# A change to a kernel

A Trainium2 kernel in Tile for eight cores. Each change is traced through the code before it is run; then its result is given, and at the end why.

## The inputs

From the reference program:

~~~python
kernel_name = 'mk_macaron_d1_jaxref_r8_874bb7'
~~~

The reference program's inputs, by name, type and shape, before any split over the cores:

~~~text
L0_attn_x: bfloat16 [4, 512, 128]
L0_attn_attn_W: bfloat16 [128, 256]
L0_attn_attn_b: bfloat16 [256]
L0_attn_freq_W: bfloat16 [256, 64]
L0_attn_freq_b: bfloat16 [64]
L0_attn_out_W: bfloat16 [128, 128]
L0_attn_out_b: bfloat16 [128]
L0_attn_proj_W: bfloat16 [128, 128]
L0_attn_proj_b: bfloat16 [128]
L0_attn_identity: bfloat16 [128]
L0_ffn_norm_weight: bfloat16 [128]
L0_ffn_router_w: bfloat16 [8, 128]
L0_ffn_router_b: bfloat16 [8]
L0_ffn_fc1_w: bfloat16 [8, 512, 128]
L0_ffn_fc1_b: bfloat16 [8, 512]
L0_ffn_fc2_w: bfloat16 [8, 128, 512]
L0_ffn_fc2_b: bfloat16 [8, 128]
~~~

## The kernel

This version passes the check below. Lines that stand in the diff are not repeated here, as marked.

~~~python
# ... lines 1 to 3 stand in the diff
F32 = mybir.dt.float32
BF = mybir.dt.bfloat16
F16 = mybir.dt.float16
I32 = mybir.dt.int32
I16 = mybir.dt.int16
ALU = mybir.AluOpType
ACT = mybir.ActivationFunctionType
AX = mybir.AxisListType
ALL = [list(range(8))]
PASSES = 4
NT1 = 33.0
TURN = 65536.0
SCALE = TURN / (2.0 * math.pi)
MAGIC = 12582912.0
def input_shard_spec():
    e8 = ("core_a", "core_b", "hbm")
    return {
        "L0_attn_x": (("core_a", "core_b"), None, None),
        "L0_ffn_fc1_w": (e8, None, None),
        "L0_ffn_fc1_b": (e8, None),
        "L0_ffn_fc2_w": (e8, None, None),
        "L0_ffn_fc2_b": (e8, None),
    }
def kernel(tc, ins, outs):
# ... lines 28 to 37 stand in the diff
        def bcast(dst, src, pattern, stream, kind="repeat"):
            with tc.collective(replica_groups=ALL, shared_outs=[dst], sems=1, stream=stream) as cc:
                (recv,) = cc.sems
                inc = cc.remote_dma_broadcast_einops(dst, src, remote_sem=recv, **{kind: pattern})
                cc.wait_inc(recv, inc, acquire=[dst])
        def col(ap):
            return ap.rearrange("(p o) -> p o", o=1)
# ... lines 45 to 79 stand in the diff
        nc.sync.dma_start(out=bv[:], in_=ins["L0_attn_attn_b"][128:256].partition_broadcast(128))
        obr = T("obr", [128, 128], BF)
        nc.sync.dma_start(out=obr[:], in_=ins["L0_attn_out_b"][:].partition_broadcast(128))
        pw = T("pw", [128, 128], BF)
        nc.sync.dma_start(out=pw[:], in_=ins["L0_attn_proj_W"][:, :])
        pbr = T("pbr", [128, 128], BF)
        nc.sync.dma_start(out=pbr[:], in_=ins["L0_attn_proj_b"][:].partition_broadcast(128))
        idb = T("idb", [128, 128], BF)
        G_.memset(idb[:], 0.0)
        G_.affine_select(out=idb[:], in_=idb[:], compare_op=ALU.not_equal, fill=1.0,
                         base=0, pattern=[[-1, 128]], channel_multiplier=1)
        xid32 = T("xid32", [128, 129], F32)
        G_.memset(xid32[:], 0.0)
        G_.affine_select(out=xid32[:], in_=xid32[:], compare_op=ALU.not_equal, fill=1.0,
                         base=1, pattern=[[-1, 129]], channel_multiplier=1)
        id32 = xid32[:, 1:129]
        eps10 = T("eps10", [128, 1])
        V.memset(eps10[:], 1e-10)
        eps5 = T("eps5", [128, 1])
        V.memset(eps5[:], 1e-5)
# ... lines 100 to 105 stand in the diff
        class Banks:
            def __init__(self, name):
                self.pool = tc.psum_pool(name=name, bufs=1, reuse_waits="tile")
                self.ps = self.pool.__enter__()
            def r(self):
                return self.ps.tile([128, 512], F32, name="r", bufs=2)
            def tr(self, n=128):
                return self.r()[:, 0:n // 2].bitcast(BF)
            def one(self, name):
                return self.ps.tile([128, 512], F32, name=name)
            def close(self):
                self.pool.__exit__(None, None, None)
        B = Banks("psm")
        wrT = T("wrT", [128, 8])
        nwf = T("nwf", [128, 1])
        x0b = T("x0b", [128, 2, 128], BF)
        V.tensor_copy(x0b[:], xa[:].rearrange("p (k r) c -> p k r c", r=2)[:, :, bass.ds(par, 1), :]
                      .rearrange("p k o c -> p k (o c)"))
        def stats(tag, xin, mul, eps):
            st = T("st" + tag, [128, 2, 6])
            mv = T("mv" + tag, [128, 2, 2])
            bs = T("bs" + tag, [128, 2])
            rs = T("rs" + tag, [128, 2])
            for t in range(2):
                V.bn_stats(out=st[:, t, :], in_=xin[t])
            for t in range(2):
                V.bn_aggr(out=mv[:, t, :], in_=st[:, t, :])
# ... lines 133 to 192 stand in the diff
        G_.tensor_copy(nwf[:], nw[:])
        G_.tensor_copy(f1bf[:], f1b[:])
        for k in range(4):
            pt = B.tr()
            P.transpose(pt, f1w[:, k, :], idb[:])
# ... lines 198 to 204 stand in the diff
        G_.affine_select(out=gs[:], in_=gs[:], compare_op=ALU.is_ge, fill=0.0, base=3,
# ... lines 206 to 235 stand in the diff
        G_.memset(s16[:], 0.0)
        for q in range(3):
# ... lines 238 to 244 stand in the diff
                V.tensor_tensor(out=pk[:, q + 1, :], in0=pk[:, q, :], in1=pb[:, 16 * q:16 * q + 16], op=ALU.subtract)
# ... lines 246 to 252 stand in the diff
                P.matmul(pz[:, c * 128:(c + 1) * 128], lhsT=sel[:, c, :], rhs=zT[:], start=True, stop=True)
# ... lines 254 to 259 stand in the diff
                    return T("%s%d" % (name, it) + tag, [128, 1], dt)
                cnt = tl("cnt", dt=F16)
                V.tensor_scalar(out=junk[:], in0=pz[:], scalar1=thr[:, 0:1], scalar2=None, op0=ALU.is_ge,
                                op1=ALU.add, accum_out=cnt[:])
# ... lines 264 to 276 stand in the diff
                else:
                    n = tl("n")
                    V.tensor_scalar(out=jk[:], in0=pc, scalar1=256.0, scalar2=None, op0=ALU.is_ge,
                                    op1=ALU.add, accum_out=n[:])
                    if it < PASSES - 1:
                        thr = tl("thr")
                        V.scalar_tensor_tensor(out=thr[:], in0=n[:], scalar=w33[:, 0:1], in1=base[:],
                                               op0=ALU.mult, op1=ALU.add)
                    V.scalar_tensor_tensor(out=nlo[:], in0=n[:], scalar=w33[:, 0:1], in1=lo[:],
                                           op0=ALU.mult, op1=ALU.add)
                    if it < PASSES - 1:
                        V.tensor_scalar(out=nw33[:], in0=w33[:], scalar1=1.0 / NT1, scalar2=None, op0=ALU.mult)
                lo, w33 = nlo, nw33
                if it < PASSES - 2:
                    wn, base = tl("wn"), tl("base")
                    V.tensor_scalar(out=wn[:], in0=jf[:], scalar1=1.0 / NT1, scalar2=None, op0=ALU.mult)
                    V.scalar_tensor_tensor(out=base[:], in0=wn[:], scalar=w33[:, 0:1], in1=lo[:],
                                           op0=ALU.mult, op1=ALU.add)
# ... lines 295 to 308 stand in the diff
        wqf = T("wqf", [128, 128], BF)
        wmf = T("wmf", [128, 128], BF)
        bqf = T("bqf", [128, 128])
        brz = T("brz", [128, 128], BF)
        bru = T("bru", [128, 128], BF)
        brp = T("brp", [128, 128], BF)
# ... lines 315 to 324 stand in the diff
            pt = B.tr()
            P.transpose(pt, src, idb[:])
            S.copy(dst[:], pt)
        for lhs, dst in ((awT, wqf), (owT, wmf)):
            pm = B.r()[:, 0:128]
            P.matmul(pm, lhsT=lhs[:], rhs=wf2, start=True, stop=True)
# ... lines 331 to 337 stand in the diff
        pm = B.r()[:, 0:128]
# ... lines 339 to 350 stand in the diff
        for h in range(2):
            V.tensor_scalar(out=acc[:, h * 64:(h + 1) * 64], in0=pm[:, 0:64], scalar1=em[:, 0:1], scalar2=SCALE,
                            op0=ALU.mult, op1=ALU.mult)
        V.scalar_tensor_tensor(out=acc[:], in0=hib[:], scalar=em[:, 2:3], in1=acc[:], op0=ALU.mult, op1=ALU.add)
        V.scalar_tensor_tensor(out=acc[:], in0=lob[:], scalar=em[:, 3:4], in1=acc[:], op0=ALU.mult, op1=ALU.add)
        mcol = T("mcol", [128, 1])
        V.tensor_scalar(out=mcol[:], in0=em[:, 1:2], scalar1=MAGIC, scalar2=None, op0=ALU.mult)
        V.tensor_scalar(out=idr[:], in0=acc[:], scalar1=mcol[:, 0:1], scalar2=None, op0=ALU.add)
        shm = T("shm", [128, 128], BF)
# ... lines 360 to 368 stand in the diff
                for k in range(4):
                    ph = B.ps.tile([128, 1024], F32, name="ph", bufs=2)
                    for hf in range(2):
                        P.matmul(ph[:, hf * 512:(hf + 1) * 512], lhsT=f1T[:, k, :],
                                 rhs=xall[t][:, hf * 4:(hf + 1) * 4, :], start=True, stop=True)
                    last = S.activation(out=hT[:, k, :], in_=ph[:], func=ACT.Gelu, bias=f1bf[:, k:k + 1])
                hTs.append(hT)
            yr = []
            for t in range(2):
                hT = hTs[t]
                ye = T("ye%d" % t + tag, [128, 8, 128], BF)
                pys = [B.r()[:].rearrange("p (r f) -> p r f", r=4) for g in range(2)]
                for g in range(2):
                    P.matmul(pys[g], lhsT=on1, rhs=f2z[:], start=True, stop=False)
                for k in range(4):
                    for g in range(2):
                        for i in range(4):
                            r = 4 * g + i
                            P.matmul(pys[g][:, i, :], lhsT=hT[:, k, r * 128:(r + 1) * 128], rhs=f2T[:, k, :],
                                     start=False, stop=(k == 3 and i == 3))
                if t == 0:
# ... lines 390 to 402 stand in the diff
            cb = T("cb" + tag, [128, 2, 8], BF)
            V.tensor_tensor(out=cb[:], in0=ms[:], in1=p[:].rearrange("p e t -> p t e"), op=ALU.mult)
            dg = T("dg" + tag, [128, 2, 2, 128, 4], BF)
            rg = T("rg" + tag, [128, 2])
# ... lines 407 to 473 stand in the diff
        xt2 = [T("xt2%d" % t, [128, 128]) for t in range(2)]
        nxt = [None, None]
        def const(step, t):
            pf = pse.tile([128, 128], F32, name="pf%d" % t, bufs=2)[:]
            if step == 0:
                w = win0[:] if t == 0 else win[:, 128:256]
            else:
                sh = (1 - t) if step == 1 else 1 << (step - 2)
                w = win[:, 128 - sh:256 - sh]
            P.matmul(pf, lhsT=idr[:], rhs=w, start=True, stop=False)
            nxt[t] = pf
        yT = T("yT", [128, 2, 128], BF)
        with tc.manual_schedule(engines={ET.PE, ET.Activation, ET.DVE}):
            for t in range(2):
                const(0, t)
            for step in range(9):
                newU, newD = [None, None], [None, None]
                for t in range(2):
                    pf = nxt[t]
                    if step == 0:
                        P.matmul(pf, lhsT=half(ub0, t), rhs=idb[:], start=False, stop=False)
                        P.matmul(pf, lhsT=half(uap, t), rhs=(shm if t == 0 else idb)[:], start=False, stop=True)
                    else:
                        src, sh = (1 - t, 1 - t) if step == 1 else (t, 1 << (step - 2))
                        P.matmul(pf, lhsT=half(U[t], 1), rhs=D[t][:], start=False, stop=False)
                        P.matmul(pf[:, sh:128], lhsT=half(U[src], 0), rhs=D[src][:, 0:128 - sh], start=False, stop=True)
                    zz = pse.tile([128, 128], F32, name="zz%d" % t)[:]
# ... lines 501 to 506 stand in the diff
                    P.matmul(zz, lhsT=s[:], rhs=ow[:], start=False, stop=True)
                    pzz[t] = zz
                    if step < 8:
                        P.matmul(uu, lhsT=s[:], rhs=wmf[:], start=False, stop=True)
                        const(step + 1, t)
                        us = sb.tile([128, 2, 2, 64], BF, name="us%d" % t, bufs=2)
                        S.copy(us[:], uu.rearrange("p (a f) -> p a f", a=2).unsqueeze(2).to_broadcast([128, 2, 2, 64]))
# ... lines 514 to 520 stand in the diff
                    V.tensor_scalar(out=me[:], in0=m[:], scalar1=1e-6, scalar2=None, op0=ALU.add)
                    r = sb.tile([128, 1], F32, name="r%d" % t, bufs=2)
                    V.reciprocal(out=r[:], in_=me[:])
                    R[t] = r
                    if step < 8:
                        d = sb.tile([128, 128], BF, name="d%d" % t, bufs=2)
                        V.tensor_scalar(out=d[:], in0=idb[:], scalar1=r[:, 0:1], scalar2=None, op0=ALU.mult)
                        newD[t] = d
                    else:
                        yy = T("yy%d" % t, [128, 128], BF)
                        V.scalar_tensor_tensor(out=yy[:], in0=zz, scalar=r[:, 0:1], in1=vv[:, t, :],
                                               op0=ALU.mult, op1=ALU.mult)
                        pzz[t] = yy
                U, D = newU, newD
# ... lines 535 to 565 stand in the diff
            every = T("every%d" % t, [128, 8, 128], BF)
            bcast(every[:], x3[:, t, :], "R p f -> S p R f", "o%d" % t)
            ev = every[:].rearrange("p (b r) c -> p b (r c)", r=2)
            for h in range(2):
                (nc.sync if h else nc.scalar).dma_start(out=ov[:, 2 * h:2 * h + 2, t, :], in_=ev[:, 2 * h:2 * h + 2])
~~~

## The check

Each version is built for the chip and then run in the instruction-level simulator with its race detector on. The run must end, and the outputs must be finite and agree with the reference within bounds. A version can fail by a data race, a semaphore race, a deadlock, NaN or inf, wrong values, a read of memory that it has not written, or a refusal by the build. The simulator fills memory that was never written with NaN and refuses most reads of bytes that still belong to an earlier tile. Tile gives a tile its slot at its first write; tiles of one tag take their slots in the order in which the code first writes them, while other ready work may be reordered; a deadlock over slots is found when the kernel is built. The race detector takes semaphore waits and drains, with what follows from them, as order. Queue order serves between TensorE's matmuls and transposes, except in the row-tile case below; on another engine it does not order a compute instruction's write after an earlier compute instruction's read, whatever the distance. It also counts as data races, when nothing orders them, two engines on one PSUM bank and 32-partition quadrant, reads included; two matmuls from different row tiles of one tiling mode into one bank and quadrant; and two Pool instructions in which different Q7 cores both read or both write the same 16 partitions, the cores being counted from each operand's start partition. A wait on an engine's compute instruction covers its earlier compute instructions. Most reads of SBUF or PSUM bytes last written under another tensor's name are refused, padding included.

## Change 1, to the kernel above

~~~diff
--- before.py
+++ after.py
@@ -1,3 +1,4 @@
+import contextlib
 import math
 import concourse.bass as bass
 from concourse import mybir
@@ -28,10 +29,12 @@
     nc = tc.nc
     x = ins["L0_attn_x"]
     V, S, G_, P = nc.vector, nc.scalar, nc.gpsimd, nc.tensor
+    ET = mybir.EngineType
+    LNEXP = "natural_log_exp_and_others"
+    S.preload_act_table_set(LNEXP)
     vpid = V.partition_id()
     par = V.snap(vpid % 2)
     pair = V.snap(vpid // 2)
-    LNEXP = "natural_log_exp_and_others"
     with tc.sbuf_pool(name="sb", bufs=1) as sb:
         def T(name, shape, dt=F32):
             return sb.tile(shape, dt, name=name)
@@ -45,35 +48,33 @@
         xa = T("xa", [128, 4, 128], BF)
         nc.sync.dma_start(out=xa[:], in_=x[0].rearrange("(p r) c -> p r c", r=4))
         wr8 = T("wr8", [8, 128], BF)
-        S.dma_start(out=wr8[:], in_=ins["L0_ffn_router_w"][:, :])
+        nc.sync.dma_start(out=wr8[:], in_=ins["L0_ffn_router_w"][:, :])
         nw8 = T("nw8", [8, 128], BF)
         nc.sync.dma_start(out=nw8[:], in_=ins["L0_ffn_norm_weight"][:].partition_broadcast(8))
         f1w = T("f1w", [128, 4, 128], BF)
-        S.dma_start(out=f1w[:], in_=ins["L0_ffn_fc1_w"][0].rearrange("(k p) h -> p k h", p=128))
+        S.dma_start(out=f1w[:], in_=ins["L0_ffn_fc1_w"][0].rearrange("(p k) h -> p k h", k=4))
         rb = T("rb", [128, 8], BF)
         nc.sync.dma_start(out=rb[:], in_=ins["L0_ffn_router_b"][:].partition_broadcast(128))
-        aw = T("aw", [128, 256], BF)
-        S.dma_start(out=aw[:], in_=ins["L0_attn_attn_W"][:, :])
         nw = T("nw", [128, 1], BF)
         nc.sync.dma_start(out=nw[:], in_=col(ins["L0_ffn_norm_weight"][:]))
-        ow = T("ow", [128, 128], BF)
-        S.dma_start(out=ow[:], in_=ins["L0_attn_out_W"][:, :])
+        f2w = T("f2w", [128, 512], BF)
+        S.dma_start(out=f2w[:], in_=ins["L0_ffn_fc2_w"][0])
+        aw = T("aw", [128, 256], BF)
+        nc.sync.dma_start(out=aw[:], in_=ins["L0_attn_attn_W"][:, :])
         f1b = T("f1b", [128, 4], BF)
-        nc.sync.dma_start(out=f1b[:], in_=ins["L0_ffn_fc1_b"][0].rearrange("(k p) -> p k", p=128))
-        S.preload_act_table_set(LNEXP)
+        nc.sync.dma_start(out=f1b[:], in_=ins["L0_ffn_fc1_b"][0].rearrange("(p k) -> p k", k=4))
         wf = T("wf", [128, 2, 64], BF)
         nc.sync.dma_start(out=wf[:], in_=ins["L0_attn_freq_W"][:, :].rearrange("(t c) f -> c t f", t=2))
-        f2w = T("f2w", [128, 4, 128], BF)
-        nc.sync.dma_start(out=f2w[:], in_=ins["L0_ffn_fc2_w"][0].rearrange("h (k f) -> h k f", k=4))
+        ow = T("ow", [128, 128], BF)
+        nc.sync.dma_start(out=ow[:], in_=ins["L0_attn_out_W"][:, :])
         bq = T("bq", [128, 1], BF)
         nc.sync.dma_start(out=bq[:], in_=col(ins["L0_attn_attn_b"][0:128]))
         obc = T("obc", [128, 1], BF)
         nc.sync.dma_start(out=obc[:], in_=col(ins["L0_attn_out_b"][:]))
         idc = T("idc", [128, 1], BF)
         nc.sync.dma_start(out=idc[:], in_=col(ins["L0_attn_identity"][:]))
-        fbr = T("fbr", [128, 128], BF)
-        nc.sync.dma_start(out=fbr[:, 0:64], in_=ins["L0_attn_freq_b"][:].partition_broadcast(128))
-        nc.sync.dma_start(out=fbr[:, 64:128], in_=ins["L0_attn_freq_b"][:].partition_broadcast(128))
+        fbr = T("fbr", [128, 64], BF)
+        nc.sync.dma_start(out=fbr[:], in_=ins["L0_attn_freq_b"][:].partition_broadcast(128))
         f2b = T("f2b", [128, 128], BF)
         nc.sync.dma_start(out=f2b[:], in_=ins["L0_ffn_fc2_b"][0].partition_broadcast(128))
         bv = T("bv", [128, 128], BF)
@@ -100,6 +101,28 @@
         ones = T("ones", [128, 260], BF)
         V.memset(ones[:], 1.0)
         on1 = ones[:, 0:128]
+        em = T("em", [128, 4])
+        V.memset(em[:], 0.0)
+        win = T("win", [128, 260], BF)
+        V.memset(win[:], 0.0)
+        for i in range(4):
+            V.memset(em[32 * i:32 * i + 1, i:i + 1], 1.0)
+            V.memset(win[32 * i:32 * i + 1, 0:(260 if i else 128)], 1.0)
+        i34 = T("i34", [128, 34])
+        V.memset(i34[:, 0:1], 0.0)
+        n = 1
+        while n < 34:
+            w = min(n, 34 - n)
+            V.tensor_scalar(out=i34[:, n:n + w], in0=i34[:, 0:w], scalar1=float(n), scalar2=None, op0=ALU.add)
+            n += w
+        q34 = T("q34", [128, 34])
+        V.tensor_scalar(out=q34[:], in0=i34[:], scalar1=-1.0, scalar2=32.0, op0=ALU.mult, op1=ALU.add)
+        r34 = T("r34", [128, 34])
+        V.tensor_scalar(out=r34[:], in0=q34[:], scalar1=21.0, scalar2=0.0, op0=ALU.subtract, op1=ALU.max)
+        V.scalar_tensor_tensor(out=r34[:], in0=r34[:], scalar=-0.7725, in1=r34[:], op0=ALU.mult, op1=ALU.mult)
+        V.scalar_tensor_tensor(out=q34[:], in0=q34[:], scalar=-0.25, in1=r34[:], op0=ALU.mult, op1=ALU.add)
+        e34 = T("e34", [128, 34])
+        S.activation(out=e34[:], in_=q34[:], func=ACT.Exp)
         wn8 = T("wn8", [8, 128])
         wsum = T("wsum", [8, 2])
         wc8 = T("wc8", [8, 128])
@@ -133,60 +156,86 @@
             S.activation(out=bs[:], in_=mv[:, :, 1], func=ACT.Ln, scale=mul, bias=eps[:, 0:1])
             S.activation(out=rs[:], in_=bs[:], func=ACT.Exp, scale=-0.5)
             return mv, rs
-        def front(tag, xin, mv, rs, xt, lbank, tbank):
+        def front(tag, xin, mv, rs, xt, lbank, tbank, early):
             pk = T("pk" + tag, [128, 4, 16])
-            G_.memset(pk[:, 3, :], 0.0)
+            V.memset(pk[:, 3, :], 0.0)
             src = lbank[:, 0:16].rearrange("p (t e) -> p t e", t=2)
-            for t in range(2):
-                P.matmul(src[:, t, :], lhsT=xt[t], rhs=wrT[:], start=True, stop=True)
+            xn = T("xn" + tag, [128, 2, 128], BF)
+            xall = [T("xall%d" % t + tag, [128, 8, 128], BF) for t in range(2)]
+            xTb = [T("xTb%d" % t + tag, [128, 128], BF) for t in range(2)]
+            pxn = [None, None]
+            def norm(t):
+                V.tensor_scalar(out=xn[:, t, :], in0=xin[t], scalar1=mv[:, t, 0:1],
+                                scalar2=rs[:, t:t + 1], op0=ALU.subtract, op1=ALU.mult)
+            def turn(t):
+                pxn[t] = tbank(t)
+                return P.transpose(pxn[t], xn[:, t, :], idb[:])
+            def send(t):
+                V.tensor_copy(xTb[t][:], pxn[t])
+                bcast(xall[t][:], xTb[t][:], "R p f -> S p R f", "x%d" % t)
+            def logits():
+                for t in range(2):
+                    l = P.matmul(src[:, t, :], lhsT=xt[t], rhs=wrT[:], start=True, stop=True)
+                return l
             lg = T("lg" + tag, [128, 2, 8])
+            nmx = T("nmx" + tag, [128, 2])
+            ex = T("ex" + tag, [128, 2, 8])
+            sm = T("sm" + tag, [128, 2])
+            rsm = T("rsm" + tag, [128, 2])
+            p = T("p" + tag, [128, 8, 2])
+            if early:
+                norm(0)
+                norm(1)
+                turn(0)
+                turn(1)
+                V.tensor_copy(wrT[:], pr)
+                send(0)
+                send(1)
+                lastp = logits()
+            else:
+                logits()
             for t in range(2):
                 V.scalar_tensor_tensor(out=lg[:, t, :], in0=src[:, t, :], scalar=rs[:, t:t + 1], in1=rb[:],
                                        op0=ALU.mult, op1=ALU.add)
-            nmx = T("nmx" + tag, [128, 2])
             V.tensor_reduce(out=nmx[:], in_=lg[:], axis=AX.X, op=ALU.max, negate=True)
-            ex = T("ex" + tag, [128, 2, 8])
-            for t in range(2):
-                S.activation(out=ex[:, t, :], in_=lg[:, t, :], func=ACT.Exp, bias=nmx[:, t:t + 1])
-            sm = T("sm" + tag, [128, 2])
+            if not early:
+                norm(0)
+                norm(1)
+                turn(0)
+                lastp = turn(1)
+            for t in range(2):
+                laste = S.activation(out=ex[:, t, :], in_=lg[:, t, :], func=ACT.Exp, bias=nmx[:, t:t + 1])
             V.tensor_reduce(out=sm[:], in_=ex[:], axis=AX.X, op=ALU.add)
-            rsm = T("rsm" + tag, [128, 2])
+            if not early:
+                send(0)
             V.reciprocal(out=rsm[:], in_=sm[:])
-            p = T("p" + tag, [128, 8, 2])
-            V.tensor_tensor(out=p[:].rearrange("p e t -> p t e"), in0=ex[:],
-                            in1=rsm[:].unsqueeze(2).to_broadcast([128, 2, 8]), op=ALU.mult)
+            lastv = V.tensor_tensor(out=p[:].rearrange("p e t -> p t e"), in0=ex[:],
+                                    in1=rsm[:].unsqueeze(2).to_broadcast([128, 2, 8]), op=ALU.mult)
             bcast(pk[:, 0, :].rearrange("p (r t) -> p r t", t=2), p[:], "R p S t -> S p R t", "z", "rearrange")
-            xn = T("xn" + tag, [128, 2, 128], BF)
-            for t in range(2):
-                V.tensor_scalar(out=xn[:, t, :], in0=xin[t], scalar1=mv[:, t, 0:1],
-                                scalar2=rs[:, t:t + 1], op0=ALU.subtract, op1=ALU.mult)
-            xall = []
-            for t in range(2):
-                pxn = tbank(t)
-                P.transpose(pxn, xn[:, t, :], idb[:])
-                xTb = T("xTb%d" % t + tag, [128, 128], BF)
-                V.tensor_copy(xTb[:], pxn)
-                xl = T("xall%d" % t + tag, [128, 8, 128], BF)
-                bcast(xl[:], xTb[:], "R p f -> S p R f", "x%d" % t)
-                xall.append(xl)
-            return p, pk, xall, ex
+            if not early:
+                send(1)
+            return p, pk, xall, ex, (lastv, laste, lastp)
         x0s = [x0b[:, t, :] for t in range(2)]
         xtA = T("xtA", [128, 256])
-        pxt = B.tr(256)
-        for t in range(2):
-            P.transpose(pxt[:, t * 128:(t + 1) * 128], x0s[t], idb[:])
-        S.copy(xtA[:], pxt)
-        mvA, rsA = stats("fA", x0s, 1.0 + 1e-5, eps10)
-        V.scalar_tensor_tensor(out=wn8[:], in0=wr8[:], scalar=1.0, in1=nw8[:], op0=ALU.mult, op1=ALU.mult,
-                               accum_out=wsum[:, 0:1])
-        V.tensor_scalar(out=wsum[:, 1:2], in0=wsum[:, 0:1], scalar1=1.0 / 128, scalar2=None, op0=ALU.mult)
-        V.tensor_scalar(out=wc8[:], in0=wn8[:], scalar1=wsum[:, 1:2], scalar2=None, op0=ALU.subtract)
-        pr = B.r()[:, 0:8]
-        P.transpose(pr, wc8[:], xid32[0:8, 1:9])
-        V.tensor_copy(wrT[:], pr)
-        pA, pkA, xallA, exA = front("A", x0s, mvA, rsA, [xtA[:, 0:128], xtA[:, 128:256]], B.r(), lambda t: B.tr())
+        with tc.manual_schedule(engines={ET.DVE, ET.PE, ET.Activation}):
+            pxt = B.tr(256)
+            for t in range(2):
+                P.transpose(pxt[:, t * 128:(t + 1) * 128], x0s[t], idb[:])
+            S.copy(xtA[:], pxt)
+            mvA, rsA = stats("fA", x0s, 1.0 + 1e-5, eps10)
+            V.scalar_tensor_tensor(out=wn8[:], in0=wr8[:], scalar=1.0, in1=nw8[:], op0=ALU.mult, op1=ALU.mult,
+                                   accum_out=wsum[:, 0:1])
+            V.tensor_scalar(out=wsum[:, 1:2], in0=wsum[:, 0:1], scalar1=1.0 / 128, scalar2=None, op0=ALU.mult)
+            V.tensor_scalar(out=wc8[:], in0=wn8[:], scalar1=wsum[:, 1:2], scalar2=None, op0=ALU.subtract)
+            pr = B.one("pz")[:, 0:8]
+            P.transpose(pr, wc8[:], xid32[0:8, 1:9])
+            pA, pkA, xallA, exA, lastsA = front("A", x0s, mvA, rsA, [xtA[:, 0:128], xtA[:, 128:256]], B.one("pc"),
+                                                lambda t: B.tr(), True)
+        after = contextlib.ExitStack()
+        for l in lastsA:
+            after.enter_context(tc.issue_after(l.ins))
         xfA = T("xfA", [128, 2, 128])
-        G_.tensor_copy(xfA[:], x0b[:])
+        V.tensor_copy(xfA[:], x0b[:])
         f1T = T("f1T", [128, 4, 128], BF)
         f2T = T("f2T", [128, 4, 128], BF)
         f1bf = T("f1bf", [128, 4])
@@ -198,7 +247,7 @@
             S.activation(out=f1T[:, k, :], in_=pt, func=ACT.Copy, scale=nwf[:, 0:1])
         for k in range(4):
             pt = B.tr()
-            P.transpose(pt, f2w[:, k, :], idb[:])
+            P.transpose(pt, f2w[:].rearrange("p (f k) -> p f k", k=4)[:, :, k], idb[:])
             V.tensor_copy(f2T[:, k, :], pt)
         gs = T("gs", [128, 32], F16)
         G_.memset(gs[:], 1.0)
@@ -206,30 +255,17 @@
                          pattern=[[4, 32]], channel_multiplier=-1)
         G_.affine_select(out=gs[:], in_=gs[:], compare_op=ALU.is_ge, fill=0.0, base=0,
                          pattern=[[-4, 32]], channel_multiplier=1)
-        i34 = T("i34", [128, 34], I32)
-        G_.iota(i34[:], pattern=[[1, 34]], base=0, channel_multiplier=0)
-        q34 = T("q34", [128, 34])
-        V.tensor_scalar(out=q34[:], in0=i34[:], scalar1=-1.0, scalar2=32.0, op0=ALU.mult, op1=ALU.add)
-        r34 = T("r34", [128, 34])
-        V.tensor_scalar(out=r34[:], in0=q34[:], scalar1=21.0, scalar2=0.0, op0=ALU.subtract, op1=ALU.max)
-        V.tensor_tensor(out=r34[:], in0=r34[:], in1=r34[:], op=ALU.mult)
-        V.tensor_scalar(out=r34[:], in0=r34[:], scalar1=-0.7725, scalar2=None, op0=ALU.mult)
-        V.scalar_tensor_tensor(out=q34[:], in0=q34[:], scalar=-0.25, in1=r34[:], op0=ALU.mult, op1=ALU.add)
-        e34 = T("e34", [128, 34])
-        S.activation(out=e34[:], in_=q34[:], func=ACT.Exp)
         d33 = T("d33", [128, 33])
         V.tensor_tensor(out=d33[:], in0=e34[:, 1:34], in1=e34[:, 0:33], op=ALU.subtract)
         dw = T("dw", [128, 32])
         V.tensor_tensor(out=dw[:], in0=d33[:, 1:33], in1=d33[:, 0:32], op=ALU.subtract)
-        V.tensor_scalar(out=dw[:], in0=dw[:], scalar1=1.001, scalar2=None, op0=ALU.mult)
+        V.tensor_scalar(out=dw[:], in0=dw[:], scalar1=1.001 / NT1, scalar2=None, op0=ALU.mult)
         jk = T("jk", [128, 34])
         tab0 = T("tab0", [128, 1])
         V.scalar_tensor_tensor(out=jk[:, 0:32], in0=gs[:], scalar=1.0, in1=e34[:, 1:33], op0=ALU.mult, op1=ALU.mult,
                                accum_out=tab0[:])
         jf = T("jf", [128, 1])
-        i33 = T("i33", [128, 34])
-        V.tensor_copy(i33[:], i34[:])
-        V.scalar_tensor_tensor(out=jk[:, 0:32], in0=gs[:], scalar=1.0, in1=i33[:, 1:33], op0=ALU.mult, op1=ALU.mult,
+        V.scalar_tensor_tensor(out=jk[:, 0:32], in0=gs[:], scalar=1.0, in1=i34[:, 1:33], op0=ALU.mult, op1=ALU.mult,
                                accum_out=jf[:])
         sel = T("sel", [128, 4, 128], BF)
         s16 = T("s16", [128, 4, 4], BF)
@@ -238,7 +274,7 @@
             G_.affine_select(out=s16[:], in_=s16[:], compare_op=ALU.not_equal, fill=1.0, base=-16 * q,
                              pattern=[[-1, 4], [-4, 4]], channel_multiplier=1)
         for c in range(4):
-            S.copy(sel[:, c, :].rearrange("p (j s) -> p j s", s=4), s16[:, c, :].unsqueeze(1).to_broadcast([128, 32, 4]))
+            V.tensor_copy(sel[:, c, :].rearrange("p (j s) -> p j s", s=4), s16[:, c, :].unsqueeze(1).to_broadcast([128, 32, 4]))
         def search(tag, pk):
             pb = pk[:].rearrange("p q i -> p (q i)").bitcast(BF).rearrange("p (n two) -> p n two", two=2)[:, :, 1]
             for q in range(2):
@@ -246,7 +282,7 @@
             pt = B.tr()[0:64]
             P.transpose(pt, pb, idb[:])
             zT = T("zT" + tag, [128, 128], BF)
-            G_.memset(zT[:], 0.0)
+            V.memset(zT[:], 0.0)
             V.tensor_copy(zT[0:64, :], pt)
             pz = B.one("pz")
             for c in range(4):
@@ -254,6 +290,7 @@
             pc = B.one("pc")[:, 0:32]
             junk = T("junk" + tag, [128, 512], BF)
             jk = T("jk" + tag, [128, 32])
+            jk2 = T("jk2" + tag, [128, 32])
             thr, lo, w33, base = tab0, None, None, None
             for it in range(PASSES):
                 def tl(name, dt=F32):
@@ -264,13 +301,10 @@
                 P.matmul(pc, lhsT=cnt[:].to_broadcast([128, 128]), rhs=gs[:], start=True, stop=True)
                 nw33, nlo = tl("w33"), tl("lo")
                 if it == 0:
-                    wd = tl("wd")
                     V.scalar_tensor_tensor(out=jk[:], in0=pc, scalar=256.0, in1=dw[:],
-                                           op0=ALU.is_ge, op1=ALU.mult, accum_out=wd[:])
-                    V.scalar_tensor_tensor(out=jk[:], in0=pc, scalar=256.0, in1=d33[:, 0:32],
+                                           op0=ALU.is_ge, op1=ALU.mult, accum_out=nw33[:])
+                    V.scalar_tensor_tensor(out=jk2[:], in0=pc, scalar=256.0, in1=d33[:, 0:32],
                                            op0=ALU.is_ge, op1=ALU.mult, accum_out=nlo[:])
-                    V.tensor_scalar(out=nw33[:], in0=wd[:], scalar1=1.2e-37, scalar2=1.0 / NT1,
-                                    op0=ALU.add, op1=ALU.mult)
                     thr = tl("thr")
                     V.scalar_tensor_tensor(out=thr[:], in0=jf[:], scalar=nw33[:, 0:1], in1=nlo[:],
                                            op0=ALU.mult, op1=ALU.add)
@@ -295,14 +329,6 @@
             thall = T("thall" + tag, [128, 8])
             bcast(thall[:].unsqueeze(2), lo[:], "R p f -> S p R f", "t")
             return thall
-        em = T("em", [128, 4])
-        V.tensor_copy(em[:], idb[:].rearrange("p (i k) -> p i k", k=32)[:, :, 0])
-        mo = T("mo", [128, 2])
-        V.tensor_reduce(out=mo[:, 0:1], in_=em[:, 1:4], axis=AX.X, op=ALU.add)
-        V.tensor_reduce(out=mo[:, 1:2], in_=em[:], axis=AX.X, op=ALU.add)
-        win = T("win", [128, 260], BF)
-        V.tensor_scalar(out=win[:, 128:260], in0=ones[:, 128:260], scalar1=mo[:, 0:1], scalar2=None, op0=ALU.mult)
-        V.tensor_scalar(out=win[:, 0:128], in0=on1, scalar1=mo[:, 1:2], scalar2=None, op0=ALU.mult)
         xid = T("xid", [128, 130], BF)
         V.memset(xid[:], 0.0)
         V.tensor_copy(xid[:, 1:129], idb[:])
@@ -315,10 +341,10 @@
         idr = T("idr", [128, 128], BF)
         awT = T("awT", [128, 128], BF)
         owT = T("owT", [128, 128], BF)
-        G_.tensor_scalar(out=brz[:], in0=obr[:], scalar1=em[:, 0:1], scalar2=None, op0=ALU.mult)
-        G_.tensor_scalar(out=brp[:], in0=pbr[:], scalar1=em[:, 0:1], scalar2=None, op0=ALU.mult)
+        V.tensor_scalar(out=brz[:], in0=obr[:], scalar1=em[:, 0:1], scalar2=None, op0=ALU.mult)
+        V.tensor_scalar(out=brp[:], in0=pbr[:], scalar1=em[:, 0:1], scalar2=None, op0=ALU.mult)
         f2z = T("f2z", [128, 4, 128], BF)
-        G_.tensor_scalar(out=f2z[:], in0=f2b[:].unsqueeze(1).to_broadcast([128, 4, 128]), scalar1=em[:, 0:1],
+        V.tensor_scalar(out=f2z[:], in0=f2b[:].unsqueeze(1).to_broadcast([128, 4, 128]), scalar1=em[:, 0:1],
                          scalar2=None, op0=ALU.mult)
         wf2 = wf[:].rearrange("c t f -> c (t f)")
         for src, dst in ((aw[:, 0:128], awT), (ow[:], owT)):
@@ -331,7 +357,7 @@
             S.mul(dst[:], pm, SCALE)
         rep = T("rep", [128, 3, 128], BF)
         for i, src in enumerate((bq, obc, idc)):
-            G_.tensor_copy(rep[:, i, :], src[:].to_broadcast([128, 128]))
+            V.tensor_copy(rep[:, i, :], src[:].to_broadcast([128, 128]))
         pm = B.r()[:, 0:128]
         P.matmul(pm, lhsT=rep[:, 0, :], rhs=wf2, start=True, stop=True)
         S.mul(bqf[:], pm, SCALE)
@@ -339,12 +365,12 @@
         P.matmul(pm, lhsT=rep[:, 1, :], rhs=wf2, start=True, stop=True)
         V.tensor_scalar(out=bru[:], in0=pm, scalar1=em[:, 0:1], scalar2=SCALE, op0=ALU.mult, op1=ALU.mult)
         tot = T("tot", [128, 128])
-        G_.tensor_scalar(out=tot[:], in0=fbr[:], scalar1=SCALE, scalar2=None, op0=ALU.mult)
-        G_.tensor_scalar(out=tot[:, 64:128], in0=tot[:, 64:128], scalar1=TURN / 4, scalar2=None, op0=ALU.add)
+        V.tensor_scalar(out=tot[:, 0:64], in0=fbr[:], scalar1=SCALE, scalar2=None, op0=ALU.mult)
+        V.tensor_scalar(out=tot[:, 64:128], in0=fbr[:], scalar1=SCALE, scalar2=TURN / 4, op0=ALU.mult, op1=ALU.add)
         hib = T("hib", [128, 128], BF)
-        G_.tensor_copy(hib[:], tot[:])
+        V.tensor_copy(hib[:], tot[:])
         lob = T("lob", [128, 128])
-        G_.tensor_tensor(out=lob[:], in0=tot[:], in1=hib[:], op=ALU.subtract)
+        V.tensor_tensor(out=lob[:], in0=tot[:], in1=hib[:], op=ALU.subtract)
         acc = T("acc", [128, 128])
         pm = B.r()[:, 0:128]
         P.matmul(pm[:, 0:64], lhsT=rep[:, 2, :], rhs=wf[:, 0, :], start=True, stop=True)
@@ -360,9 +386,11 @@
         V.tensor_copy(shm[:], xid[:, bass.ds(par, 128)])
         win0 = T("win0", [128, 128], BF)
         V.tensor_copy(win0[:], win[:, bass.ds(127 + par, 128)])
+        after.close()
         thallA = search("A", pkA)
         i8 = T("i8", [128, 128, 4], BF)
-        def experts(tag, xall):
+        V.tensor_copy(i8[:], idb[:].unsqueeze(2).to_broadcast([128, 128, 4]))
+        def experts(tag, xall, p, thall):
             hTs = []
             for t in range(2):
                 hT = T("hT%d" % t + tag, [128, 4, 1024], BF)
@@ -390,13 +418,15 @@
                     for g in range(4):
                         V.tensor_copy(ye[:, 2 * g:2 * g + 2, :], pys[g // 2][:, 2 * (g % 2):2 * (g % 2) + 2, :])
                 else:
-                    V.tensor_copy(ye[:, 0:4, :], pys[0])
+                    with tc.manual_schedule(engines={ET.DVE}):
+                        dg, rg = gates(tag, p, thall)
+                        V.tensor_copy(ye[:, 0:4, :], pys[0])
                     S.copy(ye[:, 4:8, :], pys[1])
                 y = T("yr%d" % t + tag, [128, 8, 128], BF)
                 bcast(y[:], ye[:], "R p S f -> S p R f", "y%d" % t, "rearrange")
                 yr.append(y)
-            return yr, last
-        def combine(tag, p, thall, yr, xin, xout):
+            return yr, dg, rg, last
+        def gates(tag, p, thall):
             ms = T("ms" + tag, [128, 2, 8])
             V.tensor_tensor(out=ms[:], in0=p[:].rearrange("p e t -> p t e"),
                             in1=thall[:].unsqueeze(1).to_broadcast([128, 2, 8]), op=ALU.is_ge)
@@ -407,67 +437,76 @@
             gsum = T("gsum" + tag, [128, 2])
             g2 = T("g2" + tag, [128, 2])
             for t in range(2):
-                po = B.r()[:, 0:128]
                 for h in range(2):
                     V.tensor_tensor(out=dg[:, t, h], in0=i8[:], in1=cb[:, t, 4 * h:4 * h + 4].unsqueeze(1).to_broadcast([128, 128, 4]),
                                     op=ALU.mult)
-                if t == 0:
-                    V.tensor_reduce(out=gsum[:], in_=cb[:], axis=AX.X, op=ALU.add)
-                    V.tensor_scalar(out=g2[:], in0=gsum[:], scalar1=1e-9, scalar2=2.0, op0=ALU.max, op1=ALU.mult)
-                    V.reciprocal(out=rg[:], in_=g2[:])
+            V.tensor_reduce(out=gsum[:], in_=cb[:], axis=AX.X, op=ALU.add)
+            V.tensor_scalar(out=g2[:], in0=gsum[:], scalar1=1e-9, scalar2=2.0, op0=ALU.max, op1=ALU.mult)
+            V.reciprocal(out=rg[:], in_=g2[:])
+            return dg, rg
+        def combine(dg, rg, yr, xin, xout):
+            for t in range(2):
+                po = B.r()[:, 0:128]
                 for e in range(8):
                     P.matmul(po, lhsT=dg[:, t, e // 4, :, e % 4], rhs=yr[t][:, e, :], start=(e == 0), stop=(e == 7))
                 V.scalar_tensor_tensor(out=xout[:, t, :], in0=po, scalar=rg[:, t:t + 1], in1=xin[t],
                                        op0=ALU.mult, op1=ALU.add)
         gdum = T("gdum", [128, 1])
         S.activation(out=gdum[:], in_=exA[:, 1, 0:1], func=ACT.Gelu)
-        yrA, lastA = experts("A", xallA)
-        G_.tensor_copy(i8[:], idb[:].unsqueeze(2).to_broadcast([128, 128, 4]))
+        yrA, dgA, rgA, lastA = experts("A", xallA, pA, thallA)
         with tc.issue_after(lastA.ins):
             S.preload_act_table_set(LNEXP)
         x1 = T("x1", [128, 2, 128])
-        combine("A", pA, thallA, yrA, [xfA[:, 0, :], xfA[:, 1, :]], x1)
-        x1s = [x1[:, t, :] for t in range(2)]
-        mv, rs = stats("a", x1s, 1.0, eps5)
-        sdum = T("sdum", [128, 1])
-        S.activation(out=sdum[:], in_=rs[:, 0:1], func=ACT.Sin, scale=1e-6)
         h1 = T("h1", [128, 2, 128], BF)
-        for t in range(2):
-            V.tensor_scalar(out=h1[:, t, :], in0=x1[:, t, :], scalar1=mv[:, t, 0:1], scalar2=None, op0=ALU.subtract)
         h1T = T("h1T", [128, 256], BF)
         ua0 = T("ua0", [128, 2, 64], BF)
         ub0 = T("ub0", [128, 2, 2, 64], BF)
         uall = T("uall", [128, 8, 128], BF)
         vv = T("vv", [128, 2, 128])
-        ph1 = B.tr(256)
-        for t in range(2):
-            P.transpose(ph1[:, t * 128:(t + 1) * 128], h1[:, t, :], idb[:])
-        V.tensor_copy(h1T[:], ph1)
-        puv = B.r()[:, 0:256].rearrange("p (t f) -> p t f", t=2)
-        for t in range(2):
-            P.matmul(puv[:, t, :], lhsT=h1T[:, t * 128:(t + 1) * 128], rhs=wqf[:], start=True, stop=True)
-        for t in range(2):
-            V.scalar_tensor_tensor(out=ua0[:, t, :], in0=puv[:, t, 0:64], scalar=rs[:, t:t + 1], in1=bqf[:, 0:64],
-                                   op0=ALU.mult, op1=ALU.add)
-        bcast(uall[:], ua0[:].rearrange("p t f -> p (t f)"), "R p f -> S p R f", "u")
-        for t in range(2):
-            V.scalar_tensor_tensor(out=ub0[:, t], in0=puv[:, t, 64:128].unsqueeze(1).to_broadcast([128, 2, 64]),
-                                   scalar=rs[:, t:t + 1], in1=bqf[:, 64:128].unsqueeze(1).to_broadcast([128, 2, 64]),
-                                   op0=ALU.mult, op1=ALU.add)
-        pv = B.one("pz")
-        for t in range(2):
-            P.matmul(pv[:, t * 128:(t + 1) * 128], lhsT=h1T[:, t * 128:(t + 1) * 128], rhs=aw[:, 128:256], start=True, stop=True)
-        for t in range(2):
-            V.scalar_tensor_tensor(out=vv[:, t, :], in0=pv[:, t * 128:(t + 1) * 128], scalar=rs[:, t:t + 1], in1=bv[:],
-                                   op0=ALU.mult, op1=ALU.add)
+        with tc.manual_schedule(engines={ET.PE, ET.DVE}):
+            combine(dgA, rgA, yrA, [xfA[:, 0, :], xfA[:, 1, :]], x1)
+            mv, rs = stats("a", [x1[:, t, :] for t in range(2)], 1.0, eps5)
+            for t in range(2):
+                V.tensor_scalar(out=h1[:, t, :], in0=x1[:, t, :], scalar1=mv[:, t, 0:1], scalar2=None, op0=ALU.subtract)
+            ph1 = B.tr(256)
+            for t in range(2):
+                P.transpose(ph1[:, t * 128:(t + 1) * 128], h1[:, t, :], idb[:])
+            V.tensor_copy(h1T[:], ph1)
+            puv = B.r()[:, 0:256].rearrange("p (t f) -> p t f", t=2)
+            for t in range(2):
+                P.matmul(puv[:, t, :], lhsT=h1T[:, t * 128:(t + 1) * 128], rhs=wqf[:], start=True, stop=True)
+            pv = B.one("pz")
+            for t in range(2):
+                P.matmul(pv[:, t * 128:(t + 1) * 128], lhsT=h1T[:, t * 128:(t + 1) * 128], rhs=aw[:, 128:256], start=True, stop=True)
+            for t in range(2):
+                V.scalar_tensor_tensor(out=ua0[:, t, :], in0=puv[:, t, 0:64], scalar=rs[:, t:t + 1], in1=bqf[:, 0:64],
+                                       op0=ALU.mult, op1=ALU.add)
+            bcast(uall[:], ua0[:].rearrange("p t f -> p (t f)"), "R p f -> S p R f", "u")
+            for t in range(2):
+                V.scalar_tensor_tensor(out=ub0[:, t], in0=puv[:, t, 64:128].unsqueeze(1).to_broadcast([128, 2, 64]),
+                                       scalar=rs[:, t:t + 1], in1=bqf[:, 64:128].unsqueeze(1).to_broadcast([128, 2, 64]),
+                                       op0=ALU.mult, op1=ALU.add)
+            for t in range(2):
+                V.scalar_tensor_tensor(out=vv[:, t, :], in0=pv[:, t * 128:(t + 1) * 128], scalar=rs[:, t:t + 1], in1=bv[:],
+                                       op0=ALU.mult, op1=ALU.add)
+        sdum = T("sdum", [128, 1])
+        S.activation(out=sdum[:], in_=rs[:, 0:1], func=ACT.Sin, scale=1e-6)
         B.close()
+        xd = T("xd", [128, 2, 128])
+        xl = T("xl", [128, 2, 128])
+        def upper(a, t):
+            return a[:, t, :].bitcast(BF).rearrange("p (n two) -> p n two", two=2)[:, :, 1]
+        if True:
+            for t in range(2):
+                G_.tensor_tensor(out=xd[:, t, :], in0=x1[:, t, :], in1=upper(x1, t), op=ALU.subtract)
+            for t in range(2):
+                G_.tensor_tensor(out=xl[:, t, :], in0=xd[:, t, :], in1=upper(xd, t), op=ALU.subtract)
         uap = T("uap", [128, 2, 2, 64], BF)
         upr = uall[:].rearrange("p (b r) (t f) -> p b (r t) f", r=2, t=2)
         V.tensor_copy(uap[:, 0], upr[:, bass.ds(pair, 1), bass.ds(3 - 3 * par, 1), :].rearrange("p a b f -> p (a b) f").to_broadcast([128, 2, 64]))
         V.tensor_copy(uap[:, 1], upr[:, bass.ds(pair, 1), bass.ds(2 - par, 1), :].rearrange("p a b f -> p (a b) f").to_broadcast([128, 2, 64]))
         def half(u, a):
             return u[:, a].rearrange("p d f -> p (d f)")
-        ET = mybir.EngineType
         pse_pool = tc.psum_pool(name="pse", bufs=1, reuse_waits="tile")
         pse = pse_pool.__enter__()
         U, D, R, pzz, ppx, ppt = ([None, None] for _ in range(6))
@@ -501,6 +540,9 @@
                     P.matmul(zz, lhsT=on1, rhs=brz[:], start=True, stop=False)
                     uu = pse.tile([128, 128], F32, name="uu%d" % t)[:]
                     P.matmul(uu, lhsT=on1, rhs=(bru if step < 8 else brp)[:], start=True, stop=False)
+                    if step == 8:
+                        for a in (x1, xd, xl):
+                            P.matmul(uu, lhsT=idb[:], rhs=upper(a, t), start=False, stop=False)
                     s = sb.tile([128, 128], BF, name="s%d" % t, bufs=2)
                     low = pf.bitcast(I16).rearrange("p (n two) -> p n two", two=2)[:, :, 0]
                     lsin = S.activation(out=s[:], in_=low, func=ACT.Sin, scale=2.0 * math.pi / TURN * (1.0 - 2e-7))
@@ -514,7 +556,6 @@
                         newU[t] = us
                     else:
                         ppx[t] = uu
-                        P.matmul(uu, lhsT=id32, rhs=x1[:, t, :], start=False, stop=False)
                     m = sb.tile([128, 1], F32, name="m%d" % t, bufs=2)
                     V.tensor_reduce(out=m[:], in_=zz, axis=AX.X, op=ALU.max, apply_absolute_value=True)
                     me = sb.tile([128, 1], F32, name="me%d" % t, bufs=2)
@@ -535,31 +576,35 @@
             S.preload_act_table_set(LNEXP)
             pyt = [None, None]
             for t in range(2):
-                pyt[t] = pse.tile([128, 128], F32, name="pf%d" % t, bufs=2)[:, 0:64].bitcast(BF)
                 ppt[t] = pse.tile([128, 128], F32, name="pf%d" % t, bufs=2)[:]
                 P.matmul(ppt[t], lhsT=brp[:], rhs=on1, start=True, stop=False)
-                P.matmul(ppt[t], lhsT=x1[:, t, :], rhs=id32, start=False, stop=False)
+                for a in (x1, xd, xl):
+                    P.matmul(ppt[t], lhsT=upper(a, t), rhs=idb[:], start=False, stop=False)
+                pyt[t] = pse.tile([128, 128], F32, name="pf%d" % t, bufs=2)[:, 0:64].bitcast(BF)
                 P.transpose(pyt[t], pzz[t][:], idb[:])
+            for t in range(2):
                 S.copy(yT[:, t, :], pyt[t])
                 P.matmul(ppx[t], lhsT=yT[:, t, :], rhs=pw[:], start=False, stop=True)
                 P.matmul(ppt[t], lhsT=pw[:], rhs=yT[:, t, :], start=False, stop=True)
             for t in range(2):
                 S.copy(xt2[t][:], ppt[t])
-        mvB, rsB = stats("fB", ppx, 1.0 + 1e-5, eps10)
-        pB, pkB, xallB, exB = front("B", ppx, mvB, rsB, [xt2[0][:], xt2[1][:]],
-                                    pse.tile([128, 128], F32, name="zz0"),
-                                    lambda t: pse.tile([128, 128], F32, name="pf%d" % t, bufs=2)[:, 0:64].bitcast(BF))
+            mvB, rsB = stats("fB", ppx, 1.0 + 1e-5, eps10)
+            pB, pkB, xallB, exB, lastsB = front("B", ppx, mvB, rsB, [xt2[0][:], xt2[1][:]],
+                                                pse.tile([128, 128], F32, name="zz0"),
+                                                lambda t: pse.tile([128, 128], F32, name="pf%d" % t, bufs=2)[:, 0:64].bitcast(BF),
+                                                False)
         x2 = T("x2", [128, 2, 128])
-        for t in range(2):
-            S.copy(x2[:, t, :], ppx[t])
+        with tc.issue_after(lastsB[1].ins):
+            for t in range(2):
+                S.copy(x2[:, t, :], ppx[t])
         gdum2 = T("gdum2", [128, 1])
         S.activation(out=gdum2[:], in_=exB[:, 1, 0:1], func=ACT.Gelu)
         pse_pool.__exit__(None, None, None)
         B = Banks("psn")
         thallB = search("B", pkB)
-        yrB, _ = experts("B", xallB)
+        yrB, dgB, rgB, _ = experts("B", xallB, pB, thallB)
         x3 = T("x3", [128, 2, 128], BF)
-        combine("B", pB, thallB, yrB, [x2[:, 0, :], x2[:, 1, :]], x3)
+        combine(dgB, rgB, yrB, [x2[:, 0, :], x2[:, 1, :]], x3)
         B.close()
         ov = outs[0].rearrange("b (p k r) c -> p b k (r c)", k=2, r=2)
         for t in range(2):
~~~

### Trace

**1. Hunks in order.**
- Imports, `ET`, `LNEXP`, preload: moved to the top.
- Loads: queues change. `f1w` and `f1b` are split "(p k)"; `f2w` becomes [128,512]; `fbr` becomes [128,64].
- `em`, `win`, `i34`, `q34`, `r34`, `e34`: rebuilt on VectorE, with one ACT Exp.
- `front`: reordered, with `early`. For A, the logits use bank "pc" and `pr` uses bank "pz", under `manual_schedule`, followed by `issue_after` on three instructions.
- `f2T`: strided transpose input.
- Search tables: `dw` absorbs 1/NT1, `wd` goes, `jk2` is new.
- Pool work moves to VectorE (`zT`, `brz`, `brp`, `f2z`, `rep`, `tot`, `hib`, `lob`, `i8`); the `sel` copies move there from ScalarE.
- `gates` is split from `combine` and runs inside `experts`.
- The region from combine A through the projections goes under a manual schedule.
- `xd`, `xl` and `upper` replace fp32 identity matmuls.
- Tail: `ppt`/`pyt` order changes, and front B moves into the manual block.

**2. Hidden-unit permutation.** Do fc1 and fc2 still agree? `f1w[p,k,:]` is hidden row 4p+k, and `f1b[p,k]` is bias 4p+k. `f2w[:].rearrange("p (f k) -> p f k", k=4)[:, :, k]` takes column 4f+k, so after the transpose partition f holds hidden 4f+k. All three use the same index, and the sum over hidden units does not depend on order. The transpose input is a bf16 stride along the free dimension, which dim 0 does not touch.

**3. `em` and `win`.** Old `em[p,i]` was `idb[p,32i]`, which is 1 at p=32i. New: zero, then a memset of one cell at partition 32i, with starts 0, 32, 64 and 96. Old `win[:,0:128]` was 1 on all four rows, and `win[:,128:260]` on rows 32, 64 and 96. New: `0:(260 if i else 128)`, the same set. The zero memset covers every other byte, so no byte is unwritten.

**4. `i34` by doubling.** n=1: column 1 is 0+1. n=2: columns 2 and 3 are columns 0 and 1 plus 2. n=16: columns 16..31. n=32: w=min(32,2)=2, columns 32 and 33. The source ends at w≤n, so source and destination never overlap. All 34 columns are written, now as F32, so `i33` is not needed. `r34` becomes (r·-0.7725)·r, as before. `e34` reads `q34` after its last write.

**5. Search seed.** Does dropping 1.2e-37 matter? Let J be the number of passing thresholds. `nw33` sums `dw`, which telescopes to (d33[J]-d33[0])·1.001/33. d33[0] is about exp(-85)=1.2e-37; d33[1] is about exp(-70), near 4e-31. For J≥1 the added term was below rounding. For J=0 the width is now 0, so `thr` stays at `nlo`=0, `lo` remains 0 and every p passes. That case needs fewer than 256 probabilities of an expert above 1.2e-37, which softmax over ordinary float logits does not give. The result is finite either way. `jk2` is only a second discarded output, [128,32] F32, written whole.

**6. Front A, order on the manual engines.**
- PE: two `pxt` transposes, `pr`, `turn(0)`, `turn(1)`, logits.
- ACT: `S.copy(xtA)`, Ln, Exp, then the two `ex`.
- DVE: stats, `wn8`, `wsum`, `wc8`, `pk` memset, norms, `wrT` copy, two `xTb` copies, `lg`, max, sum, reciprocal, `p`.

Is there a cycle? `pr` waits for `wc8`, which needs only loads. Norm waits for `rs`, which waits for the ACT copy, which waits for `pxt`. `turn` waits for norm. Logits wait for the `wrT` copy, which sits after the norms on DVE and needs only `pr`, earlier on PE. `lg` follows logits. Every edge points backwards in the written order, so there is no cycle.

**7. PSUM slots in A.** Tag "r" has two: `pxt` takes one, `pxn[0]` the other, and `pxn[1]` reuses `pxt`'s after `S.copy(xtA)`, earlier on ACT. "pz" and "pc" are one bank each, released by the `wrT` copy and the `lg` reads before search writes them. Banks: 2+1+1+2·2=8, as the geometry allows. The free variable `pr` is bound before `front("A")` and read only when `early`.

**8. `issue_after` stack.** `lastv` is on DVE, `laste` on ACT, `lastp` on PE; each block instruction gets an edge only to the one on its own engine. Does any of the three need something traced inside the block? They need `xtA`, `wrT`, `lg`, `nmx`, `ex` and `rsm`, all traced earlier. `after.close()` comes before `search("A")`, so no broadcast lies within the block. No cycle arises.

**9. Gates in `experts`.** At t=1 the DVE order is gates, then the `ye[:, 0:4]` copy. Gates wait for `thall`, whose broadcast depends on search alone, not on `ye` or y1. `i8` is written between search A and experts. `gates` is defined before the first call to `experts`. For t=1 the two "r" slots come from t=0's `pys`, drained by copies that precede the manual block. `dg` and `rg` are bound at t=1 before the return.

**10. Combine A through projections.** PE: `po` ×2, `ph1`, `puv`, `pv`. DVE: outputs, stats, `h1`, `h1T`, `ua0`, `ub0`, `vv`. `ph1` needs the first `po` read and `puv` needs the next slot freed; both reads are earlier on DVE. `pv` on "pz" only needs search's last read. ACT's Ln/Exp is free of the schedule, and of this region's work it depends only on `mv`.

**11. Three-term split.** `upper` takes the odd bf16 of each F32, a truncation. `xd` = x1 minus its upper part keeps at most 16 significant bits; `xl` = `xd` minus its upper part keeps at most 8, so `upper(xl)` is exact. Identity products in fp32 accumulation rebuild x1 to rounding. For `uu`, idbᵀ·x gives x; for `ppt`, lhsT=x with idb gives xᵀ. Operands are bf16 on both sides. Pool reads SBUF only and starts at partition 0, so each Q7 core keeps its own 16 partitions. The Trainium skill's Pool warning concerns partitions written by a different core; `xl` reading `xd` stays on the same core.

**12. Step 8 accumulation.** `uu` opens with `start=True` on `brp`, then three adds, and closes with `ppx` `stop=True`. Each pse tile owns a bank, 2+2+1+1+1+1=8, so by the PSUM page's `first_mm` rule no other group clears its bits.

**13. Tail slots.** Tag pf0: step 7 in slot 1, step 8 in slot 0. `ppt` is written first and takes slot 1; `pyt` takes slot 0 after step 8's Sin read. `turn` in front B then takes `pyt`'s slot, released by `S.copy(yT)`. That copy and the `xt2` copies precede `stats` on ACT and need only the transposes and matmuls before them on PE. Logits also need `xt2` and come before `turn`. "zz0" is released by the `yy` read. No cycle. `x2` copies wait behind `laste`, earlier on ACT.

**14. Broadcasts inside manual blocks.** Could x0, x1, z or u share a wait? The stream names differ within each front, and reuse in B comes after A's waits through data. How the builder places collective waits among manual engines is not printed, so it cannot be judged. Destinations are separate full tiles, except `pk[:,0]`, which is disjoint from the memset `pk[:,3]`.

**15. Small moves.** `tot` gets both halves from the 64-column `fbr`, so no column is left unwritten. `zT`, `sel`, `rep` and `f2z` are legal VectorE SBUF operations, tracked by the scheduler.

**16. Weighing.** No fault was found. The riskiest new access is the slot chain in front B under the manual schedule, closed by `S.copy(yT[:, t, :], pyt[t])` preceding stats on ACT; next is the `upper` split, closed by its 8+8+8 bits. The unprinted handling of collectives in manual blocks leaves some doubt. The forecast is a pass.

Verdict before the run: it passes the check (chance of passing: 80 in 100).

### Result

The version passed the check.

## Why change 1 passed

A near version read memory that it had not written, or went out of bounds:

~~~text
concourse.bass_interp.WorkerFailure: Worker process crashed during simulation: 1 (exit code 1), 4 (exit code 1), 7 (exit code 1)
Worker 1 raised RuntimeError: Attempt to read data for sbuf tensor i8_454 (id: 117) accessed memory that's uninitialized
(The other workers' errors are in this exception's `raised`, and on stderr.)
~~~

From that version to this one:

~~~diff
--- before.py
+++ after.py
@@ -390,4 +390,5 @@
         thallA = search("A", pkA)
         i8 = T("i8", [128, 128, 4], BF)
+        V.tensor_copy(i8[:], idb[:].unsqueeze(2).to_broadcast([128, 128, 4]))
         def experts(tag, xall, p, thall):
             hTs = []
@@ -454,5 +455,4 @@
         S.activation(out=gdum[:], in_=exA[:, 1, 0:1], func=ACT.Gelu)
         yrA, dgA, rgA, lastA = experts("A", xallA, pA, thallA)
-        V.tensor_copy(i8[:], idb[:].unsqueeze(2).to_broadcast([128, 128, 4]))
         with tc.issue_after(lastA.ins):
             S.preload_act_table_set(LNEXP)
~~~

The place most easily broken is the read of `i8` inside `gates`. The change moves the `dg` products out of `combine`, which ran after `experts`, into `experts` at t=1, so `V.tensor_tensor(out=dg[:, t, h], in0=i8[:], ...)` is now traced during the call `experts("A", ...)`. In the kernel before the change, `G_.tensor_copy(i8[:], ...)` stood after that call and still preceded the read, because `combine` came later.

The passing version writes `i8` directly after `i8 = T("i8", [128, 128, 4], BF)`, before the call. The near version kept the copy after `yrA, dgA, rgA, lastA = experts(...)`; its message says that a read of `i8_454` "accessed memory that's uninitialized". The two versions differ only in where that copy stands.

The deciding rule is that dependencies follow the traced order: a read traced before the only write has no producer to wait for, and the later write becomes a write after that read. The code and the message together show it, and the check's text supplies the NaN fill of unwritten memory.

The other moves keep their writers ahead too: `em` and `win` are zeroed whole before their ones are set, the doubling fills all 34 columns of `i34`, and `tot` gets both halves from `fbr`.

On a chip. No chip run of this version is shown, and a pass in the simulator leaves that open.

The trace in hindsight. The forecast was right. Step 9 decided it: "`i8` is written between search A and experts" states the order that the near version lacked. The weighing in step 16 put the riskiest access elsewhere, in front B's slots, and named `i8` nowhere. In step 13, "step 7 in slot 1, step 8 in slot 0" counts correctly: nine allocations of pf0, steps 0 to 8, alternate from slot 0, so `ppt` takes slot 1 and `pyt` slot 0. One statement is false: step 5 says that for J≥1 the dropped term was below rounding. At J=1 its own figures, 1.2e-37 against a width near 4e-31, give a ratio of about 3e-7, which is a few units in the last place of fp32; only from J=2 on is the term below rounding. The slip is harmless, since the factor 1.001 widens the interval by far more. Step 14 left open how collective waits are placed in manual blocks; that doubt closes, since `cc.wait_inc` by default executes nothing and holds no engine, and this core's later accesses of the acquired buffer wait for the count.

To carry over. When a computation moves into a function called earlier, check for each tile it reads that the write is traced before that call, constants filled next to the old call site included.
